# A change to a kernel

A Trainium2 kernel in raw Bass. Each change is traced through the code before it is run; then its result is given, and at the end why.

## The reference

~~~python
import numpy as np
import jax
import jax.numpy as jnp
def _softmax(x, axis=-1):
    return jax.nn.softmax(x, axis=axis)
def _gelu(x):
    return jax.nn.gelu(x, approximate=True)
def _silu(x):
    return jax.nn.silu(x)
def _sigmoid(x):
    return jax.nn.sigmoid(x)
def _layernorm(x, axis=-1, eps=1e-05):
    m = jnp.mean(x, axis=axis, keepdims=True)
    v = jnp.var(x, axis=axis, keepdims=True)
    return (x - m) / jnp.sqrt(v + eps)
def _scatter_add(tgt, idx, src, axis=0):
    return tgt.at[idx].add(src)
def _segment_sum(src, seg, n):
    return jax.ops.segment_sum(src, seg, n)
kernel_name = 'mk_rec_standalone_d1_rec_r8_76b491'
def setup_inputs(seed: int=0):
    np.random.seed(seed)
    _w = jnp.asarray
    def _rec_inputs():
        import jax
        import jax.numpy as jnp
        _rk = jax.random.key(seed)
        r_x = -9.80646e-05 + 1.00041 * jax.random.normal(jax.random.fold_in(_rk, 1), (512, 256), jnp.float32)
        return r_x
    r_x = _rec_inputs()
    def _L0_rec_setup():
        import jax, jax.numpy as jnp
        import numpy as np
        N_FEATURES = 256
        K_DIM = 16
        BATCH = 256
        key = jax.random.key(seed)
        k1, k2, k3 = jax.random.split(key, 3)
        x = jax.random.normal(k1, (BATCH, N_FEATURES), dtype=jnp.float32)
        w = jax.random.normal(k2, (N_FEATURES,), dtype=jnp.float32)
        v = jax.random.normal(k3, (N_FEATURES, K_DIM), dtype=jnp.float32)
        return {'x': x, 'w': w, 'v': v}
    _L0_rec_all = _L0_rec_setup()
    _L0_rec_in = {k: v for k, v in _L0_rec_all.items() if k in ('w', 'v')}
    del _L0_rec_all
    return {'r_x': r_x, 'L0_rec_w': _L0_rec_in['w'], 'L0_rec_v': _L0_rec_in['v']}
def reference(r_x, L0_rec_w, L0_rec_v):
    import jax
    import jax.numpy as jnp
    def _L0_rec_ref(x, w, v):
        import jax, jax.numpy as jnp
        import numpy as np
        N_FEATURES = 256
        K_DIM = 16
        BATCH = 256
        linear = w * x
        vv = v @ v.T
        inter = jnp.einsum('bi,bj,ij->bij', x, x, vv)
        B = x.shape[0]
        return jnp.concatenate([linear, inter.reshape(B, -1)], axis=1)
    y = _L0_rec_ref(r_x, L0_rec_w, L0_rec_v)
    return y
_drawn_inputs = setup_inputs
def setup_inputs(seed=0):
    import zlib
    import numpy as np
    out = dict(_drawn_inputs(seed))
    spreads = {}
    factors = {'L0_rec_w': 3.971}
    for name, (base, spread) in spreads.items():
        noise = np.random.default_rng([zlib.crc32(name.encode()), seed]).standard_normal(out[name].shape)
        drawn = base * np.exp(spread * noise) if base else spread * noise
        out[name] = jnp.asarray(drawn.astype(out[name].dtype))
    for name, factor in factors.items():
        out[name] = (out[name] * factor).astype(out[name].dtype)
    return out
~~~

## The kernel

This version passes the check below. Lines that stand in the diff are not repeated here, as marked.

~~~python
import concourse.bass as bass
from concourse import mybir
from contextlib import ExitStack
def pairwise_interactions(nc: bass.Bass, x: bass.AP, w: bass.AP, v: bass.AP, out: bass.AP):
    fp32 = mybir.dt.float32
    ALU = mybir.AluOpType
    ACT = mybir.ActivationFunctionType
    P = 128
    B, F = x.shape
    K = v.shape[1]
# ... lines 11 to 24 stand in the diff
    HALVED = 1
    TURN_AT = 3
# ... lines 27 to 52 stand in the diff
    ctx = ExitStack()
    with ctx:
        def sb(name, shape, dt=fp32):
            return ctx.enter_context(nc.sbuf_tensor(name, shape, dt))
        def sem(name):
# ... lines 58 to 84 stand in the diff
        FIRST_STEPS = BANKS - 1
        def head_bank(n, pos):
# ... lines 87 to 95 stand in the diff
            return o + 1 if n == 0 and o < 2 else HALVED + n * HEAD_EACH + o // 2 + 1
        def load_pair(engine, k, j):
# ... lines 98 to 123 stand in the diff
        v_zeroed = sem("v_zeroed")
        v_repeated = sem("v_repeated")
        v_loaded = sem("v_loaded")
        w_loaded = sem("w_loaded")
        x_pair_loaded = [sem(f"x_pair_loaded{n}") for n in range(PAIRS)]
        x_first_loaded = sem("x_first_loaded")
        x_sets_loaded = sem("x_sets_loaded")
        x_rows_loaded = sem("x_rows_loaded")
        ident_zeroed = sem("ident_zeroed")
        ident_ready = sem("ident_ready")
        head_pick_zeroed = sem("head_pick_zeroed")
        x_head_zeroed = sem("x_head_zeroed")
# ... lines 136 to 147 stand in the diff
        scales_turned = sem("scales_turned")
        scales_ready = sem("scales_ready")
        head_spread = sem("head_spread")
        pair_sides_ready = sem("pair_sides_ready")
        head_sides_ready = sem("head_sides_ready")
        spread = sem("spread")
        sides_ready = sem("sides_ready")
# ... lines 155 to 160 stand in the diff
        linear_stored = sem("linear_stored")
        block = ctx.enter_context(nc.Block())
        @block.sync
        def _(sp):
# ... lines 165 to 171 stand in the diff
                rows = inter_out[n * FOUR + e0:n * FOUR + e1, :]
                sp.dma_start(rows.rearrange("b (p f) -> p b f", p=P), head_out(n)[:, e0:e1, :]).then_inc(done, DMA)
            for j in range(2):
                sp.wait_ge(act_moved, act_count(0, j))
                sp.wait_ge(dve_moved, dve_count(0, j))
                store_head(0, j, j + 1, early_stored)
            sp.wait_ge(act_moved, act_count(0, 2))
            store_head(0, 2, 3, early_stored)
            sp.wait_ge(dve_moved, dve_count(0, 3))
            store_head(0, 3, 4, stored[0])
            sp.wait_ge(act_moved, act_count(1, 0))
            sp.wait_ge(dve_moved, dve_count(1, 1))
            store_head(1, 0, 2, early_stored)
            sp.wait_ge(act_moved, act_count(1, 2))
            sp.wait_ge(dve_moved, dve_count(1, 3))
            store_head(1, 2, 4, stored[0])
# ... lines 188 to 218 stand in the diff
                    pool.wait_ge(head_pick_ready, 1)
                    pool.memset(x_head[CHUNK:2 * CHUNK, :], 0.0).then_inc(x_head_zeroed, 1)
                    pool.memset(x_head[2 * CHUNK:P, :], 0.0).then_inc(x_head_zeroed, 1)
# ... lines 222 to 267 stand in the diff
                for e in range(FOUR):
                    rows, t = slice(e * PAD, (e + 1) * PAD), e % H
                    mm = pe.matmul(FIRST_HALVES[e][:, 0, :], pair_sides[rows, 0, t::H], pair_sides[rows, 0, :],
                                   start=True, stop=True)
                    if t == H - 1:
                        mm.then_inc(made, 1)
            def make_second_pair():
                pe.wait_ge(pair_sides_ready, 2)
                for t in range(H):
                    for e in range(2):
                        rows = slice(e * PAD, (e + 1) * PAD)
                        mm = pe.matmul(FIRST_WHOLE[e][:, t, :], pair_sides[rows, 1, t::H], pair_sides[rows, 1, :],
                                       start=True, stop=True)
                        if t == H - 1:
                            mm.then_inc(made, 1)
            def spread_sets(k, to):
                (c, g), *more = PASSES[k]
                if more == [(c + 1, g)]:
                    mm = pe.matmul(to.rearrange("p s f -> p (s f)"), pick[:, g, :],
                                   x_sets[:, c - 1:c - 1 + SETS, :].rearrange("p s f -> p (s f)"), start=True, stop=True)
                else:
                    for s, (c, g) in enumerate(PASSES[k]):
                        mm = pe.matmul(to[:, s, :], pick[:, g, :], x_of(c), start=True, stop=True)
                mm.then_inc(spread, 1)
            def head_group(n):
                if n == 1:
                    pe.wait_ge(head_vT_ready, 1)
                else:
                    pe.wait_ge(dve_moved, dve_count(n - 2, 1))
                if n < HEADS - 1:
                    if n == 1:
                        pe.wait_ge(head_pick_ready, 2)
                    spread_head(n + 1, head_bank(n, 0)[:, 0, :])
                else:
                    pe.wait_ge(pick_ready, 1)
                    pe.wait_ge(x_sets_loaded, DMA)
                    spread_sets(0, head_bank(n, 0))
                pe.wait_ge(head_sides_ready, n)
                for t in range(H):
                    for e in range(FOUR):
                        if t == 0:
                            if e == 0 and n >= 2:
# ... lines 310 to 315 stand in the diff
                                pe.wait_ge(scales_ready, SCALES_AT.index(n - 1) + 1)
                            if e == 1 and n == 1:
                                pe.wait_ge(act_moved, act_count(0, 0))
                            if e == 2 and n == 1:
                                pe.wait_ge(dve_moved, dve_count(0, 0))
                            if e == 3 and n == 1:
                                pe.wait_ge(act_moved, act_count(0, 1))
                            if e == 3 and n >= 2:
                                pe.wait_ge(act_moved, act_count(n - 1, 0))
                        rows = slice(e * PAD, (e + 1) * PAD)
                        mm = pe.matmul(head_bank(n, 1 + e)[:, t, :], sides[n % 2][rows, t::H], sides[n % 2][rows, :],
# ... lines 327 to 383 stand in the diff
            pe.wait_ge(v_repeated, 1)
            for h in range(H):
                tr = pe.transpose(HEAD_TURNED[:, 0, h * P:(h + 1) * P],
                                  head_v[:, h, :, :].rearrange("p e k -> p (e k)"), ident[:, :])
            tr.then_inc(head_turned, 1)
            work_on_zeros(WARMING[1])
            pe.wait_ge(head_pick_ready, 1)
            pe.wait_ge(x_first_loaded, DMA)
            pe.wait_ge(x_head_zeroed, 2)
            spread_head(1, FIRST_SPREAD[:, 0, :])
            make_first_pair()
            make_second_pair()
            for n in range(1, HEADS):
                head_group(n)
                if n == TURN_AT:
                    pe.wait_ge(v_wide_ready, 1)
# ... lines 400 to 423 stand in the diff
            act.wait_ge(made, 3)
            act.activation(head_out(0)[:, 2, :], FIRST_WHOLE[0][:, :, :].rearrange("p t f -> p (t f)"),
                           ACT.Copy).then_inc(act_moved, 1)
            for n in range(1, HEADS):
                for e in (0, 2):
                    act.wait_ge(made, n * FOUR + (e + 1))
                    act.activation(head_out(n)[:, e, :], head_bank(n, 1 + e)[:, :, :].rearrange("p t f -> p (t f)"),
                                   ACT.Copy).then_inc(act_moved, 1)
# ... lines 432 to 437 stand in the diff
                    act.activation(scales[:, k * (RUN // 2):(k + 1) * (RUN // 2), :].rearrange("p t g -> p (t g)"),
                                   turned_bank(n).rearrange("p h f -> p (h f)"), ACT.Copy).then_inc(scales_ready, 1)
# ... lines 440 to 468 stand in the diff
                rows = slice(0, P if k == 0 else 2 * PAD)
                dve.tensor_tensor(pair_sides[rows, k, :], HEAD_TURNED[rows, 0, :], x_pair[rows, k, :],
                                  ALU.mult).then_inc(pair_sides_ready, 1)
            dve.tensor_copy(head_vT[:, :], HEAD_TURNED[:, 0, :]).then_inc(head_vT_ready, 1)
            def make_sides(k, spread_x):
                sets = len(PASSES[k])
                dve.tensor_tensor(moving[k % 2][:, 0:sets, :], spread_x[:, 0:sets, :],
                                  vT[:, :].rearrange("p (a f) -> p a f", a=1).to_broadcast([P, sets, F]),
                                  ALU.mult).then_inc(sides_ready, 1)
            dve.wait_ge(head_vT_ready, 1)
            dve.wait_ge(head_spread, 1)
            dve.tensor_tensor(sides[1][:, :], FIRST_SPREAD[:, 0, :], head_vT[:, :], ALU.mult).then_inc(head_sides_ready, 1)
            for j in range(2):
                dve.wait_ge(made, j + 1)
                dve.tensor_copy(head_out(0)[:, j, F:2 * F], FIRST_HALVES[2 * j + 1][:, 0, :]).then_inc(dve_moved, 1)
            dve.wait_ge(made, 4)
            dve.tensor_copy(head_out(0)[:, 3, :], FIRST_WHOLE[1][:, :, :].rearrange("p t f -> p (t f)")).then_inc(dve_moved, 1)
            for n in range(1, HEADS):
                if n >= 2:
                    dve.wait_ge(made, n * FOUR)
                if n < HEADS - 1:
                    dve.wait_ge(head_spread, n + 1)
                    dve.tensor_tensor(sides[(n + 1) % 2][:, :], head_bank(n, 0)[:, 0, :], head_vT[:, :],
                                      ALU.mult).then_inc(head_sides_ready, 1)
                else:
                    dve.wait_ge(vT_ready, 1)
                    dve.wait_ge(spread, 1)
                    make_sides(0, head_bank(n, 0))
                for e in (1, 3):
                    dve.wait_ge(made, n * FOUR + (e + 1))
# ... lines 499 to 531 stand in the diff
    import concourse.bacc as _bacc
    from concourse import mybir as _mybir
    from concourse.bass_utils import run_bass_kernel_spmd as _run
    nc = _bacc.Bacc("TRN2", target_bir_lowering=False, num_devices=1)
    arrays, args = {}, []
    for name in _INS:
        a = _np.ascontiguousarray(inputs[name])
        arrays[f"in_{name}_dram"] = a
        args.append(nc.dram_tensor(f"in_{name}_dram", a.shape, _mybir.dt.from_np(a.dtype), kind="ExternalInput").ap())
    b, f = inputs['r_x'].shape
    args.append(nc.dram_tensor("out_0_dram", (b, f + f * f), _mybir.dt.float32, kind="ExternalOutput").ap())
    pairwise_interactions(nc, *args)
    r = _run(nc, [arrays], core_ids=[0])
    return r.results[0]["out_0_dram"]
~~~

## The check

Each version is built for the chip and then run in the instruction-level simulator with its race detector on. The run must end, and the outputs must be finite and agree with the reference within bounds. A version can fail by a data race, a semaphore race, a deadlock, NaN or inf, wrong values, a read of memory that it has not written, or a refusal by the build. The simulator fills memory that was never written with NaN and refuses most reads of bytes that still belong to an earlier tile.

## Change 1, to the kernel above

~~~diff
--- before.py
+++ after.py
@@ -11,14 +11,14 @@
     H = F // P
     CHUNK = 32
     CHUNKS = B // CHUNK
-    ROWS = B // P
     BANKS = 8
     DMA = 16
-    SLOTS = 4
+    SLOTS = 8
     PAD = 32
     FOUR = P // PAD
     HEADS = 8
     HEAD_STEPS = FOUR + 1
+    HEAD_STORES = 2
     HEAD_EACH = FOUR // 2
     HEAD_BATCHES = HEADS * FOUR
     PAIRS = FOUR // 2
@@ -27,26 +27,24 @@
     SCALES_AT = (5, 6)
     LINEAR_AT = 7
     FULL_SPREADS = 3
-    TILE = 64
-    TILES = P // TILE
-    BLOCK = TILE // K
-    SET = BLOCK * TILES
+    SET = P // K
+    ROWS = B // SET
     SETS = 2
     PER_CHUNK = CHUNK // SET
-    PASSES = [((1, 0),), ((2, 0),)]
-    PASSES += [((1, g), (2, g)) for g in range(1, PER_CHUNK)]
-    PASSES += [((c, g), (c + 1, g)) for c in range(3, CHUNKS - 1, 2) for g in range(PER_CHUNK)]
-    PASSES += [((CHUNKS - 1, g), (CHUNKS - 1, g + 1)) for g in range(0, PER_CHUNK, 2)]
+    PASSES = [((1, g),) for g in range(PER_CHUNK)]
+    PASSES += [((c, g), (c + 1, g)) for c in range(2, CHUNKS, 2) for g in range(PER_CHUNK)]
     LAST = len(PASSES) - 1
-    RUN = 8
+    RUN = 16
     RUNS = F // RUN
-    STORES = SETS * TILES
-    UNITS = RUN // 2
-    PAIR = 2
+    GRAM_STEPS = 9
+    MADE_STEPS = RUN - GRAM_STEPS
     MID = 4
-    PLACES = UNITS * TILES + 1
     MADE = HEADS * FOUR
     MOVED = HALVED + HEADS * HEAD_EACH
+    GRAM_AT = ((3, 0), (4, 0), (4, 1), (5, 0), (6, 0))
+    GRAM_PAIR = 2
+    GRAM_BANKS = len(GRAM_AT)
+    GRAM_EACH = -(-GRAM_BANKS // FOUR)
     WARMING = (4, 2)
     linear_out = out[:, 0:F]
     inter_out = out[:, F:F + F * F]
@@ -58,27 +56,29 @@
             return ctx.enter_context(nc.semaphore(name))
         x_head = sb("x_head", [P, F])
         x_sets = sb("x_sets", [CHUNK, CHUNKS - 1, F])
-        x_rows = sb("x_rows", [P, ROWS, F])
-        x_steps = sb("x_steps", [P, RUN, RUNS, ROWS])
-        w_rows = sb("w_rows", [P, F])
-        linear = sb("linear", [P, ROWS, F])
+        x_rows = sb("x_rows", [ROWS, SET, F])
+        x_steps = sb("x_steps", [ROWS, RUN, RUNS, SET])
+        w_rows = sb("w_rows", [ROWS, F])
+        linear = sb("linear", [ROWS, SET, F])
         ident = sb("ident", [P, P])
         v_sb = sb("v_sb", [P, H, K])
-        head_pick = sb("head_pick", [P, HEADS, P])
+        head_pick = sb("head_pick", [P, HEADS - 1, P])
         head_v = sb("head_v", [P, H, FOUR, PAD])
         head_vT = sb("head_vT", [P, F])
-        zeros = sb("zeros", [P, P])
         x_pair = sb("x_pair", [P, PAIRS, F])
         pair_sides = sb("pair_sides", [P, PAIRS, F])
         sides = [sb(f"sides{n}", [P, F]) for n in range(2)]
         pick = sb("pick", [CHUNK, PER_CHUNK, P])
-        block_mask = sb("block_mask", [P, BLOCK])
-        v_wide = sb("v_wide", [P, H, SET, K])
+        block_mask = sb("block_mask", [P, SET])
+        v_wide = sb("v_wide", [P, H, K, SET])
         vT = sb("vT", [P, F])
-        fixed = sb("fixed", [P, RUN, RUNS, BLOCK])
-        scales = sb("scales", [P, RUN, B // BLOCK])
+        gram_sides = sb("gram_sides", [P, GRAM_EACH, GRAM_PAIR, RUNS, SET])
+        gram = sb("gram", [P, GRAM_STEPS, F])
+        fixed = sb("fixed", [P, MADE_STEPS, RUNS, SET])
+        scales = sb("scales", [P, RUN, ROWS])
         moving = [sb(f"moving{n}", [P, SETS, F]) for n in range(2)]
-        inter = sb("inter", [P, SLOTS, SETS, TILES, RUN * F])
+        inter = sb("inter", [P, SLOTS, RUN * F])
+        zeros = inter[:, SLOTS - 1, 0:P]
         banks = ctx.enter_context(nc.psum_tensor("banks", [P, BANKS, H, F], fp32))
         bank = [banks[:, n, :, :] for n in range(BANKS)]
         FIRST_SPREAD, FIRST_HALVES, FIRST_WHOLE, HEAD_TURNED = bank[0], bank[1:5], bank[5:7], bank[7]
@@ -87,9 +87,15 @@
             return bank[(FIRST_STEPS + HEAD_STEPS * (n - 1) + pos) % BANKS]
         def turned_bank(n):
             return head_bank(n + 1, 2)
+        def gram_bank(n, e):
+            return head_bank(n + 1, 1 + e)
+        def gram_steps(j):
+            e = j % FOUR
+            return slice(e * PAD, (e + 1) * PAD), GRAM_PAIR * j, min(GRAM_PAIR * (j + 1), GRAM_STEPS)
         def head_out(n):
-            at = n % STORES
-            return inter[:, n // STORES, at // TILES, at % TILES, :].rearrange("p (e f) -> p e f", e=FOUR)
+            half = RUN * F // HEAD_STORES
+            at = n % HEAD_STORES * half
+            return inter[:, n // HEAD_STORES, at:at + half].rearrange("p (e f) -> p e f", e=FOUR)
         def act_count(n, o):
             return o + 1 if n == 0 and o < 2 else HALVED + n * HEAD_EACH + o // 2 + 1
         def dve_count(n, o):
@@ -98,26 +104,21 @@
             rows = (H if k == 0 else 1) * PAD
             engine.dma_start(x_pair[j * rows:(j + 1) * rows, k, :],
                              x[2 * k + j:2 * k + j + 1, :].to_broadcast([rows, F])).then_inc(x_pair_loaded[k], DMA)
-        def pair_at(k, place):
-            n = (FIRST_STEPS + HEAD_STEPS * (HEADS - 1)) // PAIR + PLACES * k + place
-            return banks[:, PAIR * (n % (BANKS // PAIR)):PAIR * (n % (BANKS // PAIR)) + PAIR, :, :]
-        def place_of(u, h):
-            return TILES * u + h + (1 if u >= UNITS // 2 else 0)
-        def act_units(k, u):
-            return MOVED + k * UNITS + u + 1
-        def dve_units(k, u):
-            return MOVED + k * UNITS + u + 1
-        def four(k, s, h):
+        AT = FIRST_STEPS + HEAD_STEPS * (HEADS - 2)
+        SPREADS = [bank[AT % BANKS], bank[(AT + 4) % BANKS]]
+        STEPS = [bank[(AT + n) % BANKS] for n in (-3, -2, -1, 1, 2, 3)]
+        def act_steps(k, a):
+            return MOVED + k * MADE_STEPS + a + 1
+        def set_number(k, s):
+            return sum(len(sets) for sets in PASSES[:k]) + s
+        def slot_of(k, s):
+            return (HEADS // HEAD_STORES + set_number(k, s)) % SLOTS
+        def stores_before(k, s):
+            n = set_number(k, s)
+            return n // SLOTS + (HEAD_STORES if slot_of(k, s) < HEADS // HEAD_STORES else 0)
+        def eight(k, s):
             c, g = PASSES[k][s]
-            return (c * CHUNK + g * SET) // BLOCK + h
-        def set_number(k, s):
-            return HEAD_BATCHES // SET + sum(len(sets) for sets in PASSES[:k]) + s
-        def slot_of(k):
-            return set_number(k, 0) // SETS % SLOTS
-        def place_in_slot(k, s):
-            return set_number(k, s) % SETS
-        def slot_uses(k):
-            return set_number(k, 0) // (SETS * SLOTS)
+            return c * PER_CHUNK + g
         def x_of(c):
             return x_head[0:CHUNK, :] if c == 0 else x_sets[:, c - 1, :]
         idle_zeroed = sem("idle_zeroed")
@@ -136,12 +137,14 @@
         picks_zeroed = sem("picks_zeroed")
         head_pick_ready = sem("head_pick_ready")
         pick_ready = sem("pick_ready")
-        mask_step = sem("mask_step")
         mask_ready = sem("mask_ready")
         head_turned = sem("head_turned")
         head_vT_ready = sem("head_vT_ready")
         v_wide_ready = sem("v_wide_ready")
         turned = sem("turned")
+        gram_sides_ready = sem("gram_sides_ready")
+        gram_made = sem("gram_made")
+        gram_ready = sem("gram_ready")
         vT_ready = sem("vT_ready")
         fixed_ready = sem("fixed_ready")
         x_steps_ready = sem("x_steps_ready")
@@ -155,6 +158,7 @@
         made = sem("made")
         act_moved = sem("act_moved")
         dve_moved = sem("dve_moved")
+        dve_filled = sem("dve_filled")
         stored = [sem(f"stored{j}") for j in range(SLOTS)]
         early_stored = sem("early_stored")
         linear_made = sem("linear_made")
@@ -165,7 +169,7 @@
             sp.dma_start(v_sb[:, :, :], v.rearrange("(h p) k -> p h k", p=P)).then_inc(v_loaded, DMA)
             load_pair(sp, 0, 1)
             load_pair(sp, 1, 1)
-            sp.dma_start(x_rows[:, :, :], x.rearrange("(p c) f -> p c f", c=ROWS)).then_inc(x_rows_loaded, DMA)
+            sp.dma_start(x_rows[:, :, :], x.rearrange("(p c) f -> p c f", c=SET)).then_inc(x_rows_loaded, DMA)
             sp.dma_start(x_sets[:, :, :],
                          x[CHUNK:B, :].rearrange("(n p) f -> p n f", p=CHUNK)).then_inc(x_sets_loaded, DMA)
             def store_head(n, e0, e1, done):
@@ -188,31 +192,29 @@
             for n in range(2, HEADS):
                 sp.wait_ge(act_moved, act_count(n, 2))
                 sp.wait_ge(dve_moved, dve_count(n, 3))
-                store_head(n, 0, FOUR, stored[n // STORES])
+                store_head(n, 0, FOUR, stored[n // HEAD_STORES])
                 if n == LINEAR_AT:
                     sp.wait_ge(linear_made, 1)
-                    sp.dma_start(linear_out.rearrange("(p c) f -> p c f", c=ROWS), linear[:, :, :]).then_inc(linear_stored, DMA)
+                    sp.dma_start(linear_out.rearrange("(p c) f -> p c f", c=SET), linear[:, :, :]).then_inc(linear_stored, DMA)
             for k, sets in enumerate(PASSES):
-                for h in range(TILES):
-                    if h == 0:
-                        sp.wait_ge(dve_moved, dve_units(k, UNITS - 1))
-                    else:
-                        sp.wait_ge(act_moved, act_units(k, UNITS - 1))
-                    for s in range(len(sets)):
-                        b = four(k, s, h) * BLOCK
-                        sp.dma_start(inter_out[b:b + BLOCK, :].rearrange("b (q f) -> q b f", q=RUNS),
-                                     inter[:, slot_of(k), place_in_slot(k, s), h, :]).then_inc(stored[slot_of(k)], DMA)
+                sp.wait_ge(act_moved, act_steps(k, MADE_STEPS - 1))
+                for s in range(len(sets)):
+                    sp.wait_ge(dve_filled, set_number(k, s) + 1)
+                    b = eight(k, s) * SET
+                    sp.dma_start(inter_out[b:b + SET, :].rearrange("b (q f) -> q b f", q=RUNS),
+                                 inter[:, slot_of(k, s), :]).then_inc(stored[slot_of(k, s)], DMA)
             sp.wait_ge(linear_stored, DMA)
             sp.wait_ge(early_stored, 4 * DMA)
             for i in range(SLOTS):
-                sp.wait_ge(stored[i], STORES * DMA * (slot_uses(LAST) + 1))
+                uses = [stores_before(k, s) + 1 for k in range(len(PASSES)) for s in range(len(PASSES[k])) if slot_of(k, s) == i]
+                sp.wait_ge(stored[i], DMA * max(uses))
         @block.gpsimd
         def _(pool):
             pool.memset(ident[:, :], 0.0).then_inc(ident_zeroed, 1)
             pool.wait_ge(ident_zeroed, 1)
             pool.affine_select(out=ident[:, :], in_=ident[:, :], compare_op=ALU.not_equal, fill=1.0,
                                base=0, pattern=[[-1, P]], channel_multiplier=1).then_inc(ident_ready, 1)
-            pool.memset(head_pick[:, 1, :], 0.0).then_inc(ident_zeroed, 1)
+            pool.memset(head_pick[:, 0, :], 0.0).then_inc(ident_zeroed, 1)
             pool.wait_ge(ident_zeroed, 2)
             for g0, g1 in ((1, 2), (2, HEADS)):
                 if g0 == 2:
@@ -222,46 +224,51 @@
                     pool.wait_ge(x_head_zeroed, 2)
                     pool.wait_ge(head_pick_zeroed, 1)
                     pool.wait_ge(v_repeated, 1)
-                columns = head_pick[:, g0:g1, :].rearrange("p g (e k) -> p (g e) k", k=PAD)
+                columns = head_pick[:, g0 - 1:g1 - 1, :].rearrange("p g (e k) -> p (g e) k", k=PAD)
                 pool.affine_select(out=columns, in_=columns, compare_op=ALU.not_equal, fill=1.0, base=-FOUR * g0,
                                    pattern=[[-1, (g1 - g0) * FOUR], [0, PAD]],
                                    channel_multiplier=1).then_inc(head_pick_ready, 1)
             pool.memset(pick[:, :, :], 0.0).then_inc(picks_zeroed, 1)
-            pool.memset(block_mask[:, :], 1.0).then_inc(picks_zeroed, 1)
             pool.wait_ge(v_loaded, DMA)
-            pool.tensor_copy(v_wide[:, :, :, :], v_sb[:, :, :].rearrange("p h (a k) -> p h a k", a=1)
-                             .to_broadcast([P, H, SET, K])).then_inc(v_wide_ready, 1)
+            pool.tensor_copy(v_wide[:, :, :, :], v_sb[:, :, :].rearrange("p h (k a) -> p h k a", a=1)
+                             .to_broadcast([P, H, K, SET])).then_inc(v_wide_ready, 1)
             pool.wait_ge(picks_zeroed, 1)
-            columns = pick[:, :, :].rearrange("p g (e k) -> p (g e) k", k=K)
+            columns = pick[:, :, :].rearrange("p g (k c) -> p g k c", c=SET)
             pool.affine_select(out=columns, in_=columns, compare_op=ALU.not_equal, fill=1.0,
-                               base=0, pattern=[[-1, CHUNK], [0, K]],
+                               base=0, pattern=[[-SET, PER_CHUNK], [0, K], [-1, SET]],
                                channel_multiplier=1).then_inc(pick_ready, 1)
-            pool.wait_ge(picks_zeroed, 2)
-            for h in range(TILES):
-                rows = block_mask[h * TILE:(h + 1) * TILE, :]
-                pool.affine_select(out=rows, in_=rows, compare_op=ALU.is_ge, fill=0.0, base=0,
-                                   pattern=[[-K, BLOCK]], channel_multiplier=1).then_inc(mask_step, 1)
-                pool.wait_ge(mask_step, h + 1)
-                pool.affine_select(out=rows, in_=rows, compare_op=ALU.is_ge, fill=0.0, base=K - 1,
-                                   pattern=[[K, BLOCK]], channel_multiplier=-1).then_inc(mask_ready, 1)
-            pool.wait_ge(mask_ready, TILES)
+            pool.wait_ge(v_wide_ready, 1)
+            pool.wait_ge(pick_ready, 1)
+            pool.wait_ge(head_vT_ready, 1)
+            for j in range(GRAM_BANKS):
+                rows, t0, t1 = gram_steps(j)
+                if j >= FOUR:
+                    pool.wait_ge(gram_sides_ready, j - FOUR + 1)
+                pool.tensor_copy(gram_sides[rows, j // FOUR, 0:t1 - t0, :, :],
+                                 head_vT[rows, :].rearrange("p (q t a) -> p t q a", t=RUN, a=1)[:, t0:t1, :, :]
+                                 .to_broadcast([PAD, t1 - t0, RUNS, SET])).then_inc(gram_sides_ready, 1)
+            pool.wait_ge(gram_sides_ready, GRAM_BANKS)
             pool.wait_ge(x_rows_loaded, DMA)
             pool.tensor_copy(x_steps[:, :, :, :], x_rows[:, :, :].rearrange("p c (q t) -> p t q c", t=RUN)).then_inc(x_steps_ready, 1)
+            pool.wait_ge(x_steps_ready, 1)
             pool.wait_ge(vT_ready, 1)
+            pool.wait_ge(mask_ready, 1)
             pool.tensor_tensor(fixed[:, :, :, :],
-                               vT[:, :].rearrange("p (q t a) -> p t q a", t=RUN, a=1).to_broadcast([P, RUN, RUNS, BLOCK]),
+                               vT[:, :].rearrange("p (q t a) -> p t q a", t=RUN, a=1)[:, GRAM_STEPS:RUN, :, :]
+                               .to_broadcast([P, MADE_STEPS, RUNS, SET]),
                                block_mask[:, :].rearrange("p (a b c) -> p a b c", a=1, b=1)
-                               .to_broadcast([P, RUN, RUNS, BLOCK]),
+                               .to_broadcast([P, MADE_STEPS, RUNS, SET]),
                                ALU.mult).then_inc(fixed_ready, 1)
+            pool.wait_ge(fixed_ready, 1)
             pool.wait_ge(w_loaded, DMA)
             pool.tensor_tensor(linear[:, :, :], x_rows[:, :, :],
-                               w_rows[:, :].rearrange("p (a f) -> p a f", a=1).to_broadcast([P, ROWS, F]),
+                               w_rows[:, :].rearrange("p (a f) -> p a f", a=1).to_broadcast([ROWS, SET, F]),
                                ALU.mult).then_inc(linear_made, 1)
         @block.tensor
         def _(pe):
             def spread_head(n, to):
                 rows = slice(0, P if n <= FULL_SPREADS else CHUNK)
-                pe.matmul(to, head_pick[rows, n, :], x_head[rows, :],
+                pe.matmul(to, head_pick[rows, n - 1, :], x_head[rows, :],
                           start=True, stop=True).then_inc(head_spread, 1)
             def make_first_pair():
                 pe.wait_ge(pair_sides_ready, 1)
@@ -310,6 +317,8 @@
                                 pe.wait_ge(act_moved, act_count(n - 2, 2))
                             if e == 1 and n >= 2:
                                 pe.wait_ge(dve_moved, dve_count(n - 2, 3))
+                            if (n - 1, e) in GRAM_AT:
+                                pe.wait_ge(gram_ready, GRAM_AT.index((n - 1, e)) + 1)
                             if e == 1 and n == TURN_AT + 1:
                                 pe.wait_ge(vT_ready, 1)
                             if e == 1 and n - 1 in SCALES_AT:
@@ -327,57 +336,57 @@
                                        start=True, stop=True)
                         if t == H - 1:
                             mm.then_inc(made, 1)
-            def make_step(k, u, n, h):
-                rows, sets = slice(h * TILE, (h + 1) * TILE), len(PASSES[k])
-                mm = pe.matmul(pair_at(k, place_of(u, h))[:, n, 0:sets, :].rearrange("p s f -> p (s f)"),
-                               fixed[rows, PAIR * u + n, :, :].rearrange("p q c -> p (q c)"),
-                               moving[k % 2][rows, 0:sets, :].rearrange("p s f -> p (s f)"), start=True, stop=True)
-                if n == PAIR - 1:
-                    mm.then_inc(made, 1)
+            def make_gram(n, e):
+                j = GRAM_AT.index((n, e))
+                rows, t0, t1 = gram_steps(j)
+                if j == 0:
+                    pe.wait_ge(gram_sides_ready, GRAM_BANKS)
+                if e == 0:
+                    pe.wait_ge(act_moved, act_count(n - 1, 2))
+                else:
+                    pe.wait_ge(dve_moved, dve_count(n - 1, 3))
+                for t in range(t1 - t0):
+                    mm = pe.matmul(gram_bank(n, e)[:, t, :],
+                                   gram_sides[rows, j // FOUR, t, :, :].rearrange("p q c -> p (q c)"), head_vT[rows, :],
+                                   start=True, stop=True)
+                mm.then_inc(gram_made, 1)
+            def make_step(k, a):
+                sets = len(PASSES[k])
+                pe.matmul(STEPS[(k * MADE_STEPS + a) % len(STEPS)][:, 0:sets, :].rearrange("p s f -> p (s f)"),
+                          fixed[:, a, :, :].rearrange("p q c -> p (q c)"),
+                          moving[k % 2][:, 0:sets, :].rearrange("p s f -> p (s f)"),
+                          start=True, stop=True).then_inc(made, 1)
+            def make_first_pass():
+                pe.wait_ge(fixed_ready, 1)
+                pe.wait_ge(sides_ready, 1)
+                pe.wait_ge(dve_moved, dve_count(HEADS - 2, 1))
+                make_step(0, 0)
+                pe.wait_ge(act_moved, act_count(HEADS - 2, 2))
+                make_step(0, 1)
+                pe.wait_ge(dve_moved, dve_count(HEADS - 2, 3))
+                make_step(0, 2)
+                pe.wait_ge(act_moved, act_count(HEADS - 1, 0))
+                make_step(0, 3)
+                pe.wait_ge(dve_moved, dve_count(HEADS - 1, 1))
+                make_step(0, 4)
+                pe.wait_ge(act_moved, act_count(HEADS - 1, 2))
+                make_step(0, 5)
+                pe.wait_ge(dve_moved, dve_count(HEADS - 1, 3))
+                spread_sets(1, SPREADS[1])
+                for a in range(len(STEPS), MADE_STEPS):
+                    pe.wait_ge(act_moved, act_steps(0, a - len(STEPS)))
+                    make_step(0, a)
             def make_pass(k):
-                if k > 0:
-                    pe.wait_ge(dve_moved, dve_units(k - 1, 2))
-                else:
-                    pe.wait_ge(act_moved, act_count(HEADS - 2, 2))
-                    pe.wait_ge(dve_moved, dve_count(HEADS - 2, 3))
-                    pe.wait_ge(fixed_ready, 1)
-                    pe.wait_ge(sides_ready, 1)
-                make_step(k, 0, 0, 0)
-                if k > 0:
-                    pe.wait_ge(act_moved, act_units(k - 1, 2))
-                make_step(k, 0, 0, 1)
-                make_step(k, 0, 1, 0)
-                make_step(k, 0, 1, 1)
-                if k > 0:
-                    pe.wait_ge(dve_moved, dve_units(k - 1, 3))
-                else:
-                    pe.wait_ge(act_moved, act_count(HEADS - 1, 2))
-                    pe.wait_ge(dve_moved, dve_count(HEADS - 1, 3))
-                make_step(k, 1, 0, 0)
-                if k > 0:
-                    pe.wait_ge(act_moved, act_units(k - 1, 3))
-                make_step(k, 1, 0, 1)
-                make_step(k, 1, 1, 0)
-                make_step(k, 1, 1, 1)
-                pe.wait_ge(dve_moved, dve_units(k, 0))
-                if k < LAST:
-                    spread_sets(k + 1, pair_at(k, MID)[:, 0, :, :])
-                pe.wait_ge(act_moved, act_units(k, 0))
-                make_step(k, 2, 0, 0)
-                pe.wait_ge(dve_moved, dve_units(k, 1))
-                make_step(k, 2, 0, 1)
-                make_step(k, 2, 1, 0)
-                make_step(k, 2, 1, 1)
-                pe.wait_ge(act_moved, act_units(k, 1))
-                make_step(k, 3, 0, 0)
-                if k < LAST:
-                    pe.wait_ge(sides_ready, k + 2)
-                make_step(k, 3, 0, 1)
-                make_step(k, 3, 1, 0)
-                make_step(k, 3, 1, 1)
+                pe.wait_ge(sides_ready, k + 1)
+                for a in range(MADE_STEPS):
+                    pe.wait_ge(act_moved, act_steps(k, a) - len(STEPS))
+                    make_step(k, a)
+                    if a == MID - 1 and k < LAST:
+                        pe.wait_ge(dve_filled, set_number(k, 0))
+                        spread_sets(k + 1, SPREADS[(k + 1) % 2])
             def work_on_zeros(n):
                 for _ in range(n):
-                    pe.matmul(FIRST_WHOLE[1][:, 0, 0:P], zeros[:, :], zeros[:, :], start=True, stop=True)
+                    pe.matmul(FIRST_WHOLE[1][:, 0, 0:P], zeros, zeros, start=True, stop=True)
             pe.wait_ge(idle_zeroed, 1)
             work_on_zeros(WARMING[0])
             pe.wait_ge(ident_ready, 1)
@@ -400,24 +409,28 @@
                     pe.wait_ge(dve_moved, dve_count(n - 1, 3))
                     for h in range(H):
                         tr = pe.transpose(turned_bank(n)[:, 0, h * P:(h + 1) * P],
-                                          v_wide[:, h, :, :].rearrange("p e k -> p (e k)"), ident[:, :])
+                                          v_wide[:, h, :, :].rearrange("p k c -> p (k c)"), ident[:, :])
                     tr.then_inc(turned, 1)
+                for m, e in GRAM_AT:
+                    if m == n:
+                        make_gram(n, e)
                 if n in SCALES_AT:
                     pe.wait_ge(x_steps_ready, 1)
                     pe.wait_ge(dve_moved, dve_count(n - 1, 3))
                     for k in range(RUN // 2):
                         t = SCALES_AT.index(n) * (RUN // 2) + k
-                        tr = pe.transpose(turned_bank(n).rearrange("p h (a b) -> p (h a) b", b=P)[:, k, :],
-                                          x_steps[:, t, :, :].rearrange("p q c -> p (q c)"), ident[:, :])
+                        tr = pe.transpose(turned_bank(n).rearrange("p h (a b) -> p (h a) b", b=ROWS)[:, k, :],
+                                          x_steps[:, t, :, :].rearrange("p q c -> p (q c)"), ident[0:ROWS, 0:ROWS])
                     tr.then_inc(scales_turned, 1)
-            for k in range(len(PASSES)):
+            make_first_pass()
+            for k in range(1, len(PASSES)):
                 make_pass(k)
         @block.scalar
         def _(act):
             load_pair(act, 0, 0)
             load_pair(act, 1, 0)
             act.dma_start(x_head[0:CHUNK, :], x[0:CHUNK, :]).then_inc(x_first_loaded, DMA)
-            act.dma_start(w_rows[:, :], w.rearrange("(a f) -> a f", a=1).to_broadcast([P, F])).then_inc(w_loaded, DMA)
+            act.dma_start(w_rows[:, :], w.rearrange("(a f) -> a f", a=1).to_broadcast([ROWS, F])).then_inc(w_loaded, DMA)
             for j in range(2):
                 act.wait_ge(made, j + 1)
                 act.activation(head_out(0)[:, j, 0:F], FIRST_HALVES[2 * j][:, 0, :], ACT.Copy).then_inc(act_moved, 1)
@@ -432,6 +445,11 @@
                 if n == TURN_AT:
                     act.wait_ge(turned, 1)
                     act.activation(vT[:, :], turned_bank(n)[:, 0, :], ACT.Copy).then_inc(vT_ready, 1)
+                for j, (m, e) in enumerate(GRAM_AT):
+                    if m == n:
+                        rows, t0, t1 = gram_steps(j)
+                        act.wait_ge(gram_made, j + 1)
+                        act.activation(gram[:, t0:t1, :], gram_bank(n, e)[:, 0:t1 - t0, :], ACT.Copy).then_inc(gram_ready, 1)
                 if n in SCALES_AT:
                     k = SCALES_AT.index(n)
                     act.wait_ge(scales_turned, k + 1)
@@ -440,29 +458,32 @@
             act.wait_ge(scales_ready, len(SCALES_AT))
             early = True
             for k, sets in enumerate(PASSES):
-                if slot_uses(k) > 0:
-                    if early:
-                        act.wait_ge(early_stored, 4 * DMA)
-                        early = False
-                    act.wait_ge(stored[slot_of(k)], slot_uses(k) * (STORES * DMA))
-                for u in range(UNITS):
-                    act.wait_ge(made, MADE + (k * UNITS + u) * TILES + 2)
-                    for n in range(PAIR):
-                        t = PAIR * u + n
-                        for s in range(len(sets)):
-                            move = act.activation(inter[:, slot_of(k), place_in_slot(k, s), 1, t * F:(t + 1) * F],
-                                                  pair_at(k, place_of(u, 1))[:, n, s, :], ACT.Copy,
-                                                  scale=scales[:, t, four(k, s, 1):four(k, s, 1) + 1])
+                for s in range(len(sets)):
+                    if stores_before(k, s) > 0:
+                        if early:
+                            act.wait_ge(early_stored, 4 * DMA)
+                            early = False
+                        act.wait_ge(stored[slot_of(k, s)], stores_before(k, s) * DMA)
+                for a in range(MADE_STEPS):
+                    act.wait_ge(made, MADE + k * MADE_STEPS + a + 1)
+                    t = GRAM_STEPS + a
+                    for s in range(len(sets)):
+                        move = act.activation(inter[:, slot_of(k, s), t * F:(t + 1) * F],
+                                              STEPS[(k * MADE_STEPS + a) % len(STEPS)][:, s, :], ACT.Copy,
+                                              scale=scales[:, t, eight(k, s):eight(k, s) + 1])
                     move.then_inc(act_moved, 1)
         @block.vector
         def _(dve):
-            dve.memset(zeros[:, :], 0.0).then_inc(idle_zeroed, 1)
+            dve.memset(zeros, 0.0).then_inc(idle_zeroed, 1)
             dve.memset(head_v[:, :, :, :], 0.0).then_inc(v_zeroed, 1)
-            dve.memset(head_pick[:, 2:HEADS, :], 0.0).then_inc(head_pick_zeroed, 1)
+            dve.memset(head_pick[:, 1:HEADS - 1, :], 0.0).then_inc(head_pick_zeroed, 1)
             dve.wait_ge(v_zeroed, 1)
             dve.wait_ge(v_loaded, DMA)
             dve.tensor_copy(head_v[:, :, :, 0:K], v_sb[:, :, :].rearrange("p h (a k) -> p h a k", a=1)
                             .to_broadcast([P, H, FOUR, K])).then_inc(v_repeated, 1)
+            dve.wait_ge(ident_ready, 1)
+            dve.tensor_reduce(block_mask[:, :], ident[:, :].rearrange("p (k c) -> p c k", c=SET),
+                              op=ALU.add, axis=mybir.AxisListType.X).then_inc(mask_ready, 1)
             dve.wait_ge(head_turned, 1)
             for k in range(PAIRS):
                 dve.wait_ge(x_pair_loaded[k], 2 * DMA)
@@ -499,33 +520,23 @@
                     dve.tensor_copy(head_out(n)[:, e, :],
                                     head_bank(n, 1 + e)[:, :, :].rearrange("p t f -> p (t f)")).then_inc(dve_moved, 1)
             dve.wait_ge(scales_ready, len(SCALES_AT))
+            dve.wait_ge(gram_ready, GRAM_BANKS)
             early = True
             for k, sets in enumerate(PASSES):
-                if slot_uses(k) > 0:
-                    if early:
-                        dve.wait_ge(early_stored, 4 * DMA)
-                        early = False
-                    dve.wait_ge(stored[slot_of(k)], slot_uses(k) * (STORES * DMA))
-                for u in range(UNITS):
-                    if u == UNITS // 2 and k < LAST:
-                        dve.wait_ge(spread, k + 2)
-                        make_sides(k + 1, pair_at(k, MID)[:, 0, :, :])
-                    dve.wait_ge(made, MADE + (k * UNITS + u) * TILES + 1)
-                    t, g, at = PAIR * u, four(k, 0, 0), place_in_slot(k, 0)
-                    if len(sets) == 1:
-                        dve.tensor_tensor(inter[:, slot_of(k), at, 0, t * F:(t + PAIR) * F]
-                                          .rearrange("p (t f) -> p t f", t=PAIR),
-                                          pair_at(k, place_of(u, 0))[:, :, 0, :],
-                                          scales[:, t:t + PAIR, g:g + 1].to_broadcast([P, PAIR, F]),
-                                          ALU.mult).then_inc(dve_moved, 1)
-                    else:
-                        step = four(k, 1, 0) - g
-                        dve.tensor_tensor(inter[:, slot_of(k), :, 0, t * F:(t + PAIR) * F]
-                                          .rearrange("p s (t f) -> p t s f", t=PAIR),
-                                          pair_at(k, place_of(u, 0)),
-                                          scales[:, t:t + PAIR, g:g + step + 1:step]
-                                          .rearrange("p t (s a) -> p t s a", a=1).to_broadcast([P, PAIR, SETS, F]),
-                                          ALU.mult).then_inc(dve_moved, 1)
+                for s in range(len(sets)):
+                    if stores_before(k, s) > 0:
+                        if early:
+                            dve.wait_ge(early_stored, 4 * DMA)
+                            early = False
+                        dve.wait_ge(stored[slot_of(k, s)], stores_before(k, s) * DMA)
+                    for t in range(GRAM_STEPS):
+                        if s * GRAM_STEPS + t == len(sets) * GRAM_STEPS // 2 and k < LAST:
+                            dve.wait_ge(spread, k + 2)
+                            make_sides(k + 1, SPREADS[(k + 1) % 2])
+                        fill = dve.scalar_tensor_tensor(inter[:, slot_of(k, s), t * F:(t + 1) * F],
+                                                        SPREADS[k % 2][:, s, :], scales[:, t, eight(k, s):eight(k, s) + 1],
+                                                        gram[:, t, :], ALU.mult, ALU.mult)
+                    fill.then_inc(dve_filled, 1)
 _INS = ['r_x', 'L0_rec_w', 'L0_rec_v']
 def kernel(**inputs):
     import numpy as _np
~~~

### Trace

1. The diff, in order.
   - Constants: SLOTS 8, HEAD_STORES 2, SET 8, ROWS 64, RUN and RUNS 16, GRAM_STEPS 9, MADE_STEPS 7, 32 passes, GRAM_AT with 5 entries.
   - Tensors: x_rows, x_steps, w_rows and linear on 64 partitions; head_pick loses a plane; gram_sides and gram are new; zeros becomes a view of inter slot 7.
   - Helpers: gram_bank, gram_steps, SPREADS, STEPS, slot_of, stores_before, eight.
   - Semaphores: gram_sides_ready, gram_made, gram_ready, dve_filled in; mask_step out.
   - sync: one store per set. gpsimd: new pick pattern, gram_sides copies, smaller fixed.
   - tensor: make_gram, make_first_pass, new make_pass, 64-row transposes.
   - scalar: moves gram and steps 9..15. vector: block_mask reduce, scalar_tensor_tensor fills for steps 0..8.

2. Does SBUF still fit? Bytes per partition: x_head 1024, x_sets 15360, x_rows 8192, x_steps 8192, w_rows 1024, linear 8192 give 41984. Adding ident 512, v_sb 128, head_pick 3584, head_v 1024, head_vT 1024 gives 48256. Then x_pair, pair_sides, sides and pick at 2048 each: 56448. block_mask 32, v_wide 1024, vT 1024: 58528. gram_sides 2048, gram 9216, fixed 3584, scales 4096, moving 4096: 81568. inter 8×4096×4 = 131072 gives 212640. The Trainium skill's SBUF page gives about 208 KiB usable, 212992. By that figure it fits by some 350 bytes; a small hidden reserve is the remaining risk.

3. Do passes cover the batches? Four singles (1,g), then 7×4 pairs for c = 2..14: 60 sets of 8 are 480 batches, plus 32 head batches are 512. `eight` at the last pass gives 14*4+3 = 59 and 63, starting at batches 472 and 504. Covered.

4. Is the arithmetic right? Output partition is q*8+c, row i = 16q+t. pick is 1 where p = 8g+c, at column 8k+c; v_wide turned gives vT[8k+c,i] = v[i,k]. The reduce `"p (k c) -> p c k"` leaves 1 where p%8 == c. So a made step gives sum_k v[i,k]v[j,k]x[b,j], scaled by x[b,i]. x_steps[p,t,q,c] = x[8p+c,16q+t], turned with a 64×64 ident, fills scales[8q+c,t,p]; eight 64-column blocks fill 512 columns. The right factors meet.

5. Do gram fills give the same product? gram_sides repeats head_vT[rows,16q+t] over c; gram[8q+c,t,j] sums 32 rows, whose upper 16 come from head_v's zeros. SPREADS holds x[b,j] on every partition with p%8 == c, and 8q+c is such a partition since K and RUNS are both 16. Steps: j = 0..4 cover 0-2, 2-4, 4-6, 6-8, 8-9. All nine are written.

6. Are scalar_tensor_tensor operands legal? in0 is PSUM, in1 and the [P,1] scalar are SBUF, all starting at partition 0. The skill allows one PSUM tensor input. The GpSimd additions touch only SBUF. The row-tile matmuls take both operands from the same 32 rows.

7. Gram banks: could make_gram overwrite unread heads? head_bank bases are 7,4,1,6,3,0,5 for n = 1..7. (3,0) uses bank 7, earlier head 2, e=2; the wait is act_count(2,2). (4,0): bank 4, head 3 e=2. (4,1): bank 5, head 3 e=3, with wait dve_count(3,3). (5,0): bank 1, head 4 e=2. (6,0): bank 6, head 5 e=2. Each wait names the last reader. The next head writes those banks after `gram_ready` index+1. Turn and scale banks are 0, 2 and 7 at n = 3, 5, 6, never that n's gram bank.

8. Is gram_sides ready in time without a cycle? PE waits for 5 at n=3. Pool needs v_wide_ready, pick_ready and head_vT_ready, all before that point; vT_ready is awaited only afterwards, for fixed. x_steps_ready comes before the vT wait. The mask's producer on DVE needs only ident_ready, after v_repeated. No cycle.

9. First pass: AT = 37, so SPREADS are banks 5 and 1, STEPS banks 2,3,4,6,7,0. Last head readers: bank 2 head 6 e=1 (dve), 3 head 6 e=2 (act), 4 head 6 e=3 (dve), 6 head 7 e=0 (act), 7 head 7 e=1 (dve), 0 head 7 e=2 (act), 1 head 7 e=3 (dve). make_first_pass waits in exactly that order. Its a=6 returns to bank 2 after act_steps(0,0) = 18, MOVED being 17.

10. Later passes: does `act_steps(k, a) - len(STEPS)` guard reuse? At k=1, a=0 the global step is 7, bank 3; the wait is 17+7+1-6 = 19, so step 1 has moved. At k=31, a=6, step 223 waits for step 217, the same residue modulo 6. Closed.

11. Spread reuse: in pass k PE waits dve_filled ≥ set_number(k,0), so pass k-1's fills from the same bank are done; its make_sides came earlier on DVE. For k=4 that is 4. The moving buffer is overwritten by make_sides(k+1) after spread ≥ k+2, which PE issues after pass k-1's matmuls; matmuls complete in program order per the Trainium skill's TensorE page.

12. Can PE and DVE block each other? DVE pass 0 pauses at t=4 for spread 2, which PE sends before needing any fill. In pass k PE needs fills of k-1; DVE pass k-1 needs spread k+1, already sent in pass k-1. sides_ready k+1 comes from that same DVE pass. The chain advances.

13. Slots: sets 0..3 go to slots 4..7 with no prior store; sets 4..7 to 0..3 with stores_before 2, matching head stores: slot 0 gets the last part of head 0 and of head 1, and slots 1..3 two whole heads each. The four other stores are covered by early_stored 64. Set 8 waits 16, set 12 waits 48. Each wait demands all increments so far on that semaphore, so partial DMA counts cannot satisfy it. Pairs take different slots. The drain takes the maximum per slot.

14. The zeros view: DVE writes it before idle_zeroed; PE reads it in warming. Slot 7's first data is set 3, filled by DVE after later PE increments, so the reads are over. Heads use slots 0..3 only. SP stores a set after act_steps(k,6) and dve_filled n+1, with all 16 steps written.

15. Remaining: head_pick index n-1 matches memsets (plane 0 by Pool, 1..6 by DVE) and selects. picks_zeroed now has one increment and one wait. linear and x_rows agree at 64×8×256.

16. Forecast: no fault was met. The riskiest access is the spread rewrite of a bank DVE fills from, closed by `pe.wait_ge(dve_filled, set_number(k, 0))`; a tight build limit is SBUF, some 350 bytes under the page's figure. A pass is expected.

Verdict before the run: it passes the check (chance of passing: 85 in 100).

### Result

The version passed the check. It also gave the right result on a Trainium2 chip.

## Why change 1 passed

A near version failed with a data race:

~~~text
PsumBankConflict: PSUM bank conflict (core 0): DVE READ(banks) and the earlier PE WRITE(banks) both use PSUM bank 7, partitions 0-31, and nothing orders them: the earlier instruction is PE instruction #108 and engine DVE is only synchronized with PE instructions through #105.
Prior Instruction I-480 :  PE Matmult wait:S[dve_moved]>=14 out=[dt.float32@banks_set+3584:[[4096, 128], [1, 256]]] in=[dt.float32@moving0_set:[[512, 128], [1, 256]], dt.float32@fixed_set:[[896, 128], [1, 128]]] start_tensor_calc=True stop_tensor_calc=True tile_size=(128, 128) tile_position=(0, 0)  update:S[made]++1
[cut]
~~~

From that version to this one:

~~~diff
--- before.py
+++ after.py
@@ -105,5 +105,5 @@
             engine.dma_start(x_pair[j * rows:(j + 1) * rows, k, :],
                              x[2 * k + j:2 * k + j + 1, :].to_broadcast([rows, F])).then_inc(x_pair_loaded[k], DMA)
-        AT = FIRST_STEPS + HEAD_STEPS * (HEADS - 1)
+        AT = FIRST_STEPS + HEAD_STEPS * (HEADS - 2)
         SPREADS = [bank[AT % BANKS], bank[(AT + 4) % BANKS]]
         STEPS = [bank[(AT + n) % BANKS] for n in (-3, -2, -1, 1, 2, 3)]
~~~

The easiest place to break was the handover from the eight heads to the passes, where `SPREADS` and `STEPS` reuse banks that heads 6 and 7 still hold. The deciding rule comes from the code and the message: a PE write to a bank must be ordered against the copy that empties it. The Trainium skill's PSUM page asks for the same guard per bank and quadrant.

`AT = FIRST_STEPS + HEAD_STEPS * (HEADS - 2)` is 37. `SPREADS` are then banks 5 and 1, and `STEPS` are banks 2, 3, 4, 6, 7, 0. Bank 5 is `head_bank(7, 0)`, where `spread_sets(0, head_bank(n, 0))` writes. The first step takes bank 2, head 6's e=1 bank, after `dve_count(HEADS - 2, 1)`, which is 14. The later waits in `make_first_pass` release the other banks in the same order.

With `HEADS - 1`, `AT` is 42 and `STEPS[0]` is bank 7, head 7's e=1 bank. The message fits: I-480 waits `S[dve_moved]>=14` and writes `banks_set+3584`, which is 7 × 512. The DVE read is likely the head 7, e=1 `tensor_copy`, which needs a count of 16 to be covered. `SPREADS[0]` also becomes bank 2 while the pass 0 spread lies in bank 5; the message shown does not report on that.

The trace in hindsight. The forecast was right. Step 9 decided it: it computes 37, lists banks 2, 3, 4, 6, 7, 0 and pairs each with its last head reader and wait. That is exactly the pairing the near version loses. Step 7's base 5 for n = 7 also shows that pass 0's spread is in `SPREADS[0]`, though the trace never joins the two. Step 16 names the later spread rewrite as riskiest and leaves this handover out.

The recounts agree: 212640 bytes, 60 sets, `MOVED` 17, and step 223 waiting for step 217. The build settles step 2's doubt: the tensors fit.

To carry over. When a rotating PSUM bank map is replaced by fixed banks at a phase change, compute each bank number and match the wait before its first write to that bank's last reader. Also check that a buffer written under the old name is the one read under the new name.
